# First attention layer: causal mask moved from Pool to the Vector engine, fourth power redivided between the two, TensorE job order rearranged

A Trainium2 kernel in raw Bass, reviewed for correctness before it was run.

## The reference

~~~python
import numpy as np
import jax
import jax.numpy as jnp
def _softmax(x, axis=-1):
    return jax.nn.softmax(x, axis=axis)
def _gelu(x):
    return jax.nn.gelu(x, approximate=True)
def _silu(x):
    return jax.nn.silu(x)
def _sigmoid(x):
    return jax.nn.sigmoid(x)
def _layernorm(x, axis=-1, eps=1e-05):
    m = jnp.mean(x, axis=axis, keepdims=True)
    v = jnp.var(x, axis=axis, keepdims=True)
    return (x - m) / jnp.sqrt(v + eps)
def _scatter_add(tgt, idx, src, axis=0):
    return tgt.at[idx].add(src)
def _segment_sum(src, seg, n):
    return jax.ops.segment_sum(src, seg, n)
kernel_name = 'mk_seq_postln_d2_jaxref_r8_158de6'
def setup_inputs(seed: int=0):
    np.random.seed(seed)
    _w = jnp.asarray
    def _L0_attn_setup():
        import jax, jax.numpy as jnp
        import numpy as np
        N_HEAD = 16
        POWER = 4
        key = jax.random.key(seed)
        k0, k1, k2 = jax.random.split(key, 3)
        B, T, C = (2, 256, 128)
        x = jax.random.normal(k0, (B, T, C), dtype=jnp.float32)
        W_attn = jax.random.normal(k1, (C, 3 * C), dtype=jnp.float32) * 0.02
        b_attn = jnp.zeros((3 * C,), dtype=jnp.float32)
        W_proj = jax.random.normal(k2, (C, C), dtype=jnp.float32) * 0.02
        b_proj = jnp.zeros((C,), dtype=jnp.float32)
        score_gain = jnp.asarray(4.0, dtype=jnp.float32)
        return {'x': x, 'W_attn': W_attn, 'b_attn': b_attn, 'W_proj': W_proj, 'b_proj': b_proj, 'score_gain': score_gain}
    _L0_attn_in = _L0_attn_setup()
    def _L0_ffn_setup():
        import jax, jax.numpy as jnp
        import numpy as np
        E = 16
        F_C = 2.0
        D = 128
        I = 4 * D
        IS = 2 * D
        B, S = (4, 128)
        key = jax.random.key(seed)
        ks = jax.random.split(key, 8)
        w = 0.02
        return {'hidden_states': jax.random.normal(ks[0], (B, S, D), dtype=jnp.float32), 'gate_w': jax.random.normal(ks[1], (E, D), dtype=jnp.float32) * w, 'Wg': jax.random.normal(ks[2], (E, I, D), dtype=jnp.float32) * w, 'Wu': jax.random.normal(ks[3], (E, I, D), dtype=jnp.float32) * w, 'Wd': jax.random.normal(ks[4], (E, D, I), dtype=jnp.float32) * w, 'Sg': jax.random.normal(ks[5], (IS, D), dtype=jnp.float32) * w, 'Su': jax.random.normal(ks[6], (IS, D), dtype=jnp.float32) * w, 'Sd': jax.random.normal(ks[7], (D, IS), dtype=jnp.float32) * w}
    _L0_ffn_in = _L0_ffn_setup()
    def _L1_attn_setup():
        import math
        import jax, jax.numpy as jnp
        import numpy as np
        D_MODEL = 128
        N_HEADS = 16
        D_K = D_MODEL // N_HEADS
        D_C = 32
        B, S = (2, 256)
        key = jax.random.key(seed)
        ks = jax.random.split(key, 7)
        sd = lambda fan_in: 1.0 / math.sqrt(fan_in)
        return {'x': jax.random.normal(ks[0], (B, S, D_MODEL), dtype=jnp.float32), 'W_dq': jax.random.uniform(ks[1], (D_MODEL, D_C), minval=-sd(D_MODEL), maxval=sd(D_MODEL), dtype=jnp.float32), 'W_uq': jax.random.uniform(ks[2], (D_C, N_HEADS * D_K), minval=-sd(D_C), maxval=sd(D_C), dtype=jnp.float32), 'W_dkv': jax.random.uniform(ks[3], (D_MODEL, D_C), minval=-sd(D_MODEL), maxval=sd(D_MODEL), dtype=jnp.float32), 'W_uk': jax.random.uniform(ks[4], (D_C, N_HEADS * D_K), minval=-sd(D_C), maxval=sd(D_C), dtype=jnp.float32), 'W_uv': jax.random.uniform(ks[5], (D_C, N_HEADS * D_K), minval=-sd(D_C), maxval=sd(D_C), dtype=jnp.float32), 'W_o': jax.random.uniform(ks[6], (N_HEADS * D_K, D_MODEL), minval=-sd(N_HEADS * D_K), maxval=sd(N_HEADS * D_K), dtype=jnp.float32)}
    _L1_attn_in = _L1_attn_setup()
    def _L1_ffn_setup():
        import jax, jax.numpy as jnp
        import numpy as np
        B, S, D, F, E, K = (4, 256, 128, 256, 8, 2)
        key = jax.random.key(seed)
        k0, k1, k2, k3, k4 = jax.random.split(key, 5)
        sD = 1.0 / np.sqrt(D).astype(np.float32)
        sF = 1.0 / np.sqrt(F).astype(np.float32)
        return {'hidden_states': jax.random.normal(k0, (B, S, D), jnp.float32), 'Wg': jax.random.normal(k1, (D, E), jnp.float32) * sD, 'W1': jax.random.normal(k2, (E, D, F), jnp.float32) * sD, 'W3': jax.random.normal(k3, (E, D, F), jnp.float32) * sD, 'W2': jax.random.normal(k4, (E, F, D), jnp.float32) * sF}
    _L1_ffn_in = _L1_ffn_setup()
    _d = {'L0_attn_x': _L0_attn_in['x'], 'L0_attn_W_attn': _L0_attn_in['W_attn'], 'L0_attn_b_attn': _L0_attn_in['b_attn'], 'L0_attn_W_proj': _L0_attn_in['W_proj'], 'L0_attn_b_proj': _L0_attn_in['b_proj'], 'L0_attn_score_gain': _L0_attn_in['score_gain'], 'L0_ffn_gate_w': _L0_ffn_in['gate_w'], 'L0_ffn_Wg': _L0_ffn_in['Wg'], 'L0_ffn_Wu': _L0_ffn_in['Wu'], 'L0_ffn_Wd': _L0_ffn_in['Wd'], 'L0_ffn_Sg': _L0_ffn_in['Sg'], 'L0_ffn_Su': _L0_ffn_in['Su'], 'L0_ffn_Sd': _L0_ffn_in['Sd'], 'L1_attn_W_dq': _L1_attn_in['W_dq'], 'L1_attn_W_uq': _L1_attn_in['W_uq'], 'L1_attn_W_dkv': _L1_attn_in['W_dkv'], 'L1_attn_W_uk': _L1_attn_in['W_uk'], 'L1_attn_W_uv': _L1_attn_in['W_uv'], 'L1_attn_W_o': _L1_attn_in['W_o'], 'L1_ffn_Wg': _L1_ffn_in['Wg'], 'L1_ffn_W1': _L1_ffn_in['W1'], 'L1_ffn_W3': _L1_ffn_in['W3'], 'L1_ffn_W2': _L1_ffn_in['W2']}
    _x0 = _d['L0_attn_x']
    _d['L0_attn_x'] = jax.random.normal(jax.random.fold_in(jax.random.key(seed), 1), (2, 1024, 128), dtype=_x0.dtype)
    del _x0
    return _d
def reference(L0_attn_x, L0_attn_W_attn, L0_attn_b_attn, L0_attn_W_proj, L0_attn_b_proj, L0_attn_score_gain, L0_ffn_gate_w, L0_ffn_Wg, L0_ffn_Wu, L0_ffn_Wd, L0_ffn_Sg, L0_ffn_Su, L0_ffn_Sd, L1_attn_W_dq, L1_attn_W_uq, L1_attn_W_dkv, L1_attn_W_uk, L1_attn_W_uv, L1_attn_W_o, L1_ffn_Wg, L1_ffn_W1, L1_ffn_W3, L1_ffn_W2):
    def _L0_attn_ref(x, W_attn, b_attn, W_proj, b_proj, score_gain):
        import jax, jax.numpy as jnp
        import numpy as np
        N_HEAD = 16
        POWER = 4
        B, T, C = x.shape
        H = N_HEAD
        D = C // H
        qkv = x @ W_attn + b_attn
        q, k, v = jnp.split(qkv, 3, axis=-1)
        to_heads = lambda t: t.reshape(B, T, H, D).transpose(0, 2, 1, 3)
        q, k, v = (to_heads(q), to_heads(k), to_heads(v))
        s = jnp.einsum('bhtd,bhsd->bhts', q, k)
        s = s - s.mean(axis=-1, keepdims=True)
        mad = jnp.abs(s).mean(axis=-1, keepdims=True) + 1e-06
        s = s / mad * score_gain
        causal = jnp.tril(jnp.ones((T, T), dtype=bool))
        s = jnp.where(causal[None, None], s, jnp.asarray(-1000.0, s.dtype))
        r = jnp.maximum(s, 0.0) ** POWER
        att = r / (r.sum(axis=-1, keepdims=True) + 1e-06)
        y = jnp.einsum('bhts,bhsd->bhtd', att, v)
        y = y.transpose(0, 2, 1, 3).reshape(B, T, C)
        return y @ W_proj + b_proj
    def _L0_ffn_ref(hidden_states, gate_w, Wg, Wu, Wd, Sg, Su, Sd):
        import jax, jax.numpy as jnp
        import numpy as np
        E = 16
        F_C = 2.0
        D = 128
        I = 4 * D
        IS = 2 * D
        B, S = (4, 128)
        b, s, d = hidden_states.shape
        T = b * s
        C = int(T * F_C / E)
        flat_x = hidden_states.reshape(T, d)
        logits = flat_x @ gate_w.T
        scores = jax.nn.softmax(logits, axis=-1).T
        topk_weight, topk_idx = jax.lax.top_k(scores, C)
        xg = flat_x[topk_idx]
        g = jnp.einsum('ecd,eid->eci', xg, Wg)
        u = jnp.einsum('ecd,eid->eci', xg, Wu)
        h = jax.nn.gelu(g, approximate=False) * u
        eo = jnp.einsum('eci,edi->ecd', h, Wd)
        eo = eo * topk_weight[..., None]
        flat_out = jnp.zeros_like(flat_x).at[topk_idx.reshape(-1)].add(eo.reshape(-1, d))
        out = flat_out.reshape(b, s, d)
        sg = hidden_states @ Sg.T
        su = hidden_states @ Su.T
        shared = jax.nn.gelu(sg, approximate=False) * su @ Sd.T
        return out + shared
    def _L1_attn_ref(x, W_dq, W_uq, W_dkv, W_uk, W_uv, W_o):
        import math
        import jax, jax.numpy as jnp
        import numpy as np
        D_MODEL = 128
        N_HEADS = 16
        D_K = D_MODEL // N_HEADS
        D_C = 32
        B, S = (2, 256)
        Bx, Sx, _ = x.shape
        c_q = x @ W_dq
        Q = (c_q @ W_uq).reshape(Bx, Sx, N_HEADS, D_K)
        c_kv = x @ W_dkv
        K = (c_kv @ W_uk).reshape(Bx, Sx, N_HEADS, D_K)
        V = (c_kv @ W_uv).reshape(Bx, Sx, N_HEADS, D_K)
        scores = jnp.einsum('bqhd,bkhd->bhqk', Q, K) / math.sqrt(D_K)
        causal = jnp.tril(jnp.ones((Sx, Sx), dtype=bool))
        scores = jnp.where(causal, scores, -jnp.inf)
        attn = jax.nn.softmax(scores, axis=-1)
        out = jnp.einsum('bhqk,bkhd->bqhd', attn, V).reshape(Bx, Sx, N_HEADS * D_K)
        return out @ W_o
    def _L1_ffn_ref(hidden_states, Wg, W1, W3, W2):
        import jax, jax.numpy as jnp
        import numpy as np
        B, S, D, F, E, K = (4, 256, 128, 256, 8, 2)
        b, s, d = hidden_states.shape
        e = Wg.shape[1]
        x = hidden_states.reshape(-1, d)
        t = x.shape[0]
        gates = jax.nn.softmax(x @ Wg, axis=-1)
        top_g, top_i = jax.lax.top_k(gates, K)
        top_g = top_g / top_g.sum(axis=-1, keepdims=True)
        w = jnp.zeros((t, e), x.dtype).at[jnp.arange(t)[:, None], top_i].add(top_g)
        gate_h = jax.nn.silu(jnp.einsum('td,edf->etf', x, W1))
        up = jnp.einsum('td,edf->etf', x, W3)
        y = jnp.einsum('etf,efd->etd', gate_h * up, W2)
        out = jnp.einsum('te,etd->td', w, y)
        return out.reshape(b, s, d)
    x = L0_attn_x
    x = _layernorm(x + _L0_attn_ref(x, L0_attn_W_attn, L0_attn_b_attn, L0_attn_W_proj, L0_attn_b_proj, L0_attn_score_gain), axis=-1)
    x = _layernorm(x + _L0_ffn_ref(x, L0_ffn_gate_w, L0_ffn_Wg, L0_ffn_Wu, L0_ffn_Wd, L0_ffn_Sg, L0_ffn_Su, L0_ffn_Sd), axis=-1)
    x = _layernorm(x + _L1_attn_ref(x, L1_attn_W_dq, L1_attn_W_uq, L1_attn_W_dkv, L1_attn_W_uk, L1_attn_W_uv, L1_attn_W_o), axis=-1)
    x = _layernorm(x + _L1_ffn_ref(x, L1_ffn_Wg, L1_ffn_W1, L1_ffn_W3, L1_ffn_W2), axis=-1)
    return x
_drawn_inputs = setup_inputs
def setup_inputs(seed=0):
    import zlib
    import numpy as np
    out = dict(_drawn_inputs(seed))
    spreads = {'L0_attn_b_attn': (0.0, 0.1), 'L0_attn_b_proj': (0.0, 0.1)}
    factors = {'L0_ffn_gate_w': 5.746,
     'L0_ffn_Wg': 7.765,
     'L0_ffn_Wu': 4.384,
     'L0_ffn_Wd': 4.185,
     'L1_attn_W_dq': 3.147,
     'L1_attn_W_uq': 3.197,
     'L1_attn_W_uk': 3.568}
    for name, (base, spread) in spreads.items():
        noise = np.random.default_rng([zlib.crc32(name.encode()), seed]).standard_normal(out[name].shape)
        drawn = base * np.exp(spread * noise) if base else spread * noise
        out[name] = jnp.asarray(drawn.astype(out[name].dtype))
    for name, factor in factors.items():
        out[name] = (out[name] * factor).astype(out[name].dtype)
    return out
~~~

## The kernel before

This version passed the check below.

Parts that the change does not touch are left out, as marked.

~~~python
from contextlib import ExitStack
import concourse.bass as bass
from concourse import mybir
F32 = mybir.dt.float32
BF16 = mybir.dt.bfloat16
F16 = mybir.dt.float16
I32 = mybir.dt.int32
U32 = mybir.dt.uint32
ALU = mybir.AluOpType
ACT = mybir.ActivationFunctionType
AX = mybir.AxisListType
P = 128
B = 2
T = 1024
NT = B * T // P
KT = T // P
H = 16
D = P // H
HQ = 4
NQ = B * H // HQ
BANK = 512
REP = 3
ROWS = REP * REP * D
VW = 32
EPS_LN = 1e-5
STEPS = [(0,)] + [(kt, KT - kt) for kt in range(1, KT // 2)] + [(KT // 2,)]
NS = len(STEPS)
def pieces(s):
    out, at = [], 0
    for kt in STEPS[s]:
        out.append((kt, at, T - kt * P))
        at += T - kt * P
    return out, at
def cut(lo, hi, edges):
    out, at = [], lo
    while at < hi:
        nxt = min(hi, ((at - edges) // BANK + 1) * BANK + edges)
        out.append((at, nxt))
        at = nxt
    return out
def score_cuts(s):
    return [(kt, a, b, kt * P + a - at) for kt, at, n in pieces(s)[0] for a, b in cut(at, at + n, 0)]
def value_cuts(s):
    return [(kt, at + qa - kt * P, qa, qb) for kt, at, n in pieces(s)[0] for qa, qb in cut(kt * P, T, 0)]
def spread(main, extra):
    out, done = [], 0
    for n, item in enumerate(main):
        out.append(item)
        upto = len(extra) * (n + 1) // len(main)
        out += extra[done:upto]
        done = upto
    return out + extra[done:]
TAIL = [(i, hh) for i in range(KT - 1) for hh in range(HQ)]
TAIL_AT = [len(TAIL) * s // NS for s in range(NS + 1)]
def step_jobs(s):
    return spread([("c", hh) for hh in range(HQ)], [("u", n) for n in range(TAIL_AT[s], TAIL_AT[s + 1])])
E0 = 16
I0 = 4 * P
CAP = 2 * B * T // E0
NH = CAP // P
IS = 2 * P
EB = P // E0
XW = P + E0
E1 = 8
TOP = 2
F1 = 2 * P
DC = 32
MROWS = ROWS + REP
NEG = -1e30
CH = B * T // BANK
CT = BANK // P
SCORE_BITS = 30
MAX_JOBS = [((0, CT * 2, 2), [(0, 0, P), (4, BANK, P)]), ((1, CT * 2, 2), [(1, 0, 2 * P), (5, BANK, 2 * P)]),
# ... lines 74 to 76 left out
MAX = [(hh, n) for hh in range(HQ) for n in range(len(MAX_JOBS))]
MAX_AT = [len(MAX) * s // NS for s in range(NS + 1)]
def build(nc, a, out):
    with ExitStack() as whole:
        def sem(name):
            return whole.enter_context(nc.semaphore(name))
        def dram(name, shape, dt):
            return nc.dram_tensor(name, shape, dt, kind="Internal").ap()
        def sb(name, shape, dt, scope=whole):
            return scope.enter_context(nc.sbuf_tensor(name, shape, dt))
# ... lines 87 to 94 left out
        causal_ps = [whole.enter_context(nc.psum_tensor(f"causal_ps{i}", [P, T], F32)) for i in range(2)]
        tail_ps = whole.enter_context(nc.psum_tensor("tail_ps", [P, T], F32))
        acc_ps = whole.enter_context(nc.psum_tensor("acc_ps", [P, T], F32))
        banks = [t[:, h * BANK:(h + 1) * BANK] for t in (causal_ps[0], causal_ps[1], tail_ps, acc_ps)
                 for h in range(2)]
        X = sb("X", [P, NT, P], F32)
        XT = sb("XT", [P, NT * P], F32)
        Y = sb("Y", [P, B, KT, P], F32)
        ident = sb("ident", [P, P], F32)
        Z = sb("Z", [P, NT, P], F32)
# ... lines 105 to 109 left out
        YT = sb("YT", [P, 2, BANK], F32)
        A = ExitStack()
# ... lines 112 to 120 left out
        QS = sb("QS", [P, 2, HQ, T], BF16, A)
        KS = sb("KS", [P, 2, HQ, T], BF16, A)
        VS = sb("VS", [P, 2, KT, HQ * VW], F32, A)
# ... lines 124 to 168 left out
        M = ExitStack()
# ... lines 170 to 175 left out
        S = sb("S", [P, NT, E0], F32, M)
# ... lines 177 to 179 left out
        SC = sb("SC", [P, 2, P], F32, M)
# ... lines 181 to 216 left out
        G = sb("G", [P, 4, NH, XW], F32, M)
        w_tok = sb("w_tok", [P, 4, NH], F32, M)
        GT = sb("GT", [P, 2, CAP], F32, M)
# ... lines 220 to 226 left out
        N = ExitStack()
# ... lines 228 to 230 left out
        QM = sb("QM", [P, 2, HQ, T], BF16, N)
        KM = sb("KM", [P, 2, HQ, T], BF16, N)
        QE = sb("QE", [P, 2, HQ, T], BF16, N)
        KE = sb("KE", [P, 2, HQ, T], BF16, N)
        VE = sb("VE", [P, 2, KT, HQ * VW], F32, N)
        EX = sb("EX", [P, 2, HQ, T], F32, N)
# ... lines 237 to 250 left out
        F = ExitStack()
        gate1 = sb("gate1", [P, E1], F32, F)
        GG = sb("GG", [P, NT, E1], F32, F)
# ... lines 254 to 258 left out
        GW = sb("GW", [P, NT, E1], F32, F)
        WT = sb("WT", [P, E1, NT], F32, F)
# ... lines 261 to 360 left out
        def _(sp):
            sp.dma_start(w_attn[:, :], a["w_attn"]).then_inc(w_in, 16)
            sp.dma_start(XT[:, 0:T], a["xT"][:, 0:T]).then_inc(xT_in[0], 16)
            sp.dma_start(b_cols[:, :], a["b_cols"]).then_inc(w_in, 16)
            sp.dma_start(b_v[:, :], a["b_attn"][2 * P:3 * P].unsqueeze(0).broadcast_to([P, P])).then_inc(w_in, 16)
            sp.dma_start(w_proj[:, :], a["w_proj"]).then_inc(w_in, 16)
            sp.dma_start(YT[:, 0, 0:P], a["b_proj"].unsqueeze(0).broadcast_to([P, P])).then_inc(w_in, 16)
            sp.dma_start(gain[:, :], a["gain"].broadcast_to([P, 1])).then_inc(w_in, 16)
            sp.dma_start(XT[:, T:2 * T], a["xT"][:, T:2 * T]).then_inc(xT_in[1], 16)
            sp.dma_start(X[:, :, :], a["x"].rearrange("(i p) c -> p i c", p=P)).then_inc(x_in, 16)
            for m in range(2 * B):
                b = m // 2
                for n in range(REP):
                    sp.wait_ge(part_done, REP * m + n + 1)
                    dst = k_rows[b * P:(b + 1) * P, :, n, :] if m % 2 else q_rows[b * P:(b + 1) * P, n, :, :]
                    sp.dma_start(dst, pt[n][:, :].unsqueeze(1).broadcast_to([P, REP, T])).then_inc(part_out[n], 16)
                if m % 2:
                    sp.wait_ge(v_sb, b + 1)
# ... lines 379 to 431 left out
            for m in range(2 * B):
                b = m // 2
                for n in range(REP):
                    sp.wait_ge(partE, REP * m + n + 1)
                    dst = k_rows[b * P:(b + 1) * P, :, n, :] if m % 2 else q_rows[b * P:(b + 1) * P, n, :, :]
                    sp.dma_start(dst, ptE[n][:, :].unsqueeze(1).broadcast_to([P, REP, T])).then_inc(partE_out[n], 16)
                if m % 2:
                    sp.wait_ge(vE_sb, b + 1)
# ... lines 440 to 500 left out
        def _(pe):
# ... lines 502 to 520 left out
            def causal(g, par, s, hh):
                at_least(pe, relu_done, HQ * NS * g + HQ * s + hh - 1)
                for kt, c0, c1, q0 in score_cuts(s):
                    mm = pe.matmul(causal_ps[hh % 2][:, c0:c1], KS[0:ROWS, par, hh, kt * P:(kt + 1) * P],
                                   QS[0:ROWS, par, hh, q0:q0 + c1 - c0], start=True, stop=True)
                mm.then_inc(causal_full, 1)
            def tail(g, par, n):
# ... lines 528 to 535 left out
                mm.then_inc(tail_full, 1)
            def sums(g, par, s, powered):
                rp, cuts = (par + s) % 2, value_cuts(s)
                def group(k):
                    kt, c0, qa, qb = cuts[k]
                    if k == 0 and powered:
                        pe.wait_ge(fourth_pool, NS * g + s + 1)
                        pe.wait_ge(fourth_dve, NS * g + s + 1)
                    if k == 0 and not powered:
                        pe.wait_ge(relu_done, HQ * NS * g + HQ * (s + 1))
                        if s == 0:
                            at_least(pe, acc_out, g)
                    for hh in range(HQ):
                        src, w = (R4, VS[:, par, kt, hh * VW:(hh + 1) * VW]) if powered else (R1, sum_sel[:, :])
                        last = powered and kt == STEPS[-2 if qb <= BANK else -1][0]
                        mm = pe.matmul(acc_ps[hh * VW:(hh + 1) * VW, qa:qb], w,
                                       src[:, rp, hh, c0:c0 + qb - qa],
                                       start=(kt == 0 and not powered), stop=last, tile_position=(0, hh * VW))
                    if k == len(cuts) - 1:
                        mm.then_inc(step_summed if powered else relu_summed, 1)
                return [lambda k=k: group(k) for k in range(len(cuts))]
            def turn(g):
                pe.wait_ge(acc_out, g + 1)
                for i in range(KT):
                    mm = pe.transpose(tail_ps[:, i * P:(i + 1) * P], Ysb[:, i * P:(i + 1) * P], ident[:, :])
                mm.then_inc(turned, 1)
            def quad(g, k, par, first=False):
                pe.wait_ge(stack_in[par], 16 * 3 * (k + 1))
                for s in range(NS):
                    if s == 3 and not first:
                        pe.wait_ge(tail_done, len(TAIL) * g + TAIL_AT[3])
                        turn(g - 1)
                    back = []
                    if s != 1 and not (first and s == 0):
                        back += sums(g, par, s - 1, False) if s else sums(g - 1, 1 - par, NS - 1, False)
                    if not (first and s < 2):
                        back += sums(g, par, s - 2, True) if s >= 2 else sums(g - 1, 1 - par, NS - 2 + s, True)
                    jobs = [(lambda kind=kind, n=n: causal(g, par, s, n) if kind == "c" else tail(g, par, n))
                            for kind, n in step_jobs(s)]
                    if s == 1:
                        for job in spread(jobs, back) + sums(g, par, 0, False):
                            job()
                    else:
                        for job in spread(jobs, back):
                            job()
            quad(0, 0, 0, first=True)
            with pe.Fori(0, NQ // 2 - 1) as j:
                quad(2 * j + 1, j, 1)
                quad(2 * j + 2, j + 1, 0)
            quad(NQ - 1, NQ // 2 - 1, 1)
            for job in (sums(NQ - 1, 1, NS - 1, False) + sums(NQ - 1, 1, NS - 2, True)
                        + sums(NQ - 1, 1, NS - 1, True)):
                job()
            pe.wait_ge(tail_done, len(TAIL) * NQ)
            turn(NQ - 1)
            def project(layer):
                pe.wait_ge(e_normed if layer else normed, NQ)
                for n in range(CH + 1):
                    if n < CH:
                        at_least(pe, yt_sb, CH * layer + n - 1)
                        for i in range(CT):
                            t = n * CT + i
# ... lines 598 to 601 left out
                    if n:
                        pe.wait_ge(yt_sb, CH * layer + n)
                        at_least(pe, z_sb, CH * layer + n - 2 if n > 2 else 0)
                        for i in range(CT):
                            mm = pe.matmul(banks[2 + (n - 1) % 2][:, i * P:(i + 1) * P],
# ... lines 607 to 646 left out
            pe.wait_ge(found, 1)
            pe.transpose(banks[1][:, 0:P], thr[:, 0:1].bitcast(F32).broadcast_to([P, P]), ident[:, :]
                         ).then_inc(thr_full, 1)
            pe.wait_ge(marked, 2)
# ... lines 651 to 789 left out
            def turn_exp(g):
# ... lines 791 to 793 left out
                mm.then_inc(e_turned, 1)
            def run_all(jobs):
                for job in jobs:
                    job()
# ... lines 798 to 802 left out
            for g in range(2):
# ... lines 804 to 807 left out
                turn_max(g)
            def exp_quad(g, k, par, with_max, first=False):
                pe.wait_ge(exp_in[par], 16 * 4 * (k + 1))
                if with_max:
# ... lines 812 to 818 left out
                if with_max:
                    pe.wait_ge(max_done, len(MAX) * (g + 3))
                    turn_max(g + 2)
                if not first:
                    pe.wait_ge(m_sb, g + 3 if with_max else NQ)
                    at_least(pe, e_normed, g - 1)
                    turn_exp(g - 1)
            exp_quad(0, 0, 0, True, first=True)
            exp_quad(1, 0, 1, True)
            with pe.Fori(1, NQ // 2 - 1) as j:
                exp_quad(2 * j, j, 0, True)
                exp_quad(2 * j + 1, j, 1, True)
            exp_quad(NQ - 2, NQ // 2 - 1, 0, False)
            exp_quad(NQ - 1, NQ // 2 - 1, 1, False)
            run_all(exp_sums(NQ - 1, 1, NS - 1))
            pe.wait_ge(e_normed, NQ - 1)
# ... lines 835 to 844 left out
            KF = F1 // P
            def ffn_up(e, k, n, first):
                for m in range(KF):
                    c = CH * KF * e + KF * n + m
                    ring = (KF * n + m) % 2
                    if not (first and n == 0):
                        pe.wait_ge(f_hid, c - 1)
                    for w, o in ((w1, 0), (w3, 1)):
# ... lines 853 to 855 left out
            def ffn_down(e, k, n, first):
                pe.wait_ge(f_hid, CH * KF * e + KF * (n + 1))
                if not (first and n < 2):
                    pe.wait_ge(f_acc, CH * e + n - 1)
                for i in range(CT):
# ... lines 861 to 864 left out
            def ffn_two(e, kk, first):
                for k in range(2):
# ... lines 867 to 869 left out
                    for n in range(CH):
                        if n + 1 < CH:
                            ffn_up(e + k, k, n + 1, False)
                        ffn_down(e + k, k, n, first_k)
            ffn_two(0, 0, True)
            with pe.Fori(1, E1 // 2) as j:
                ffn_two(2 * j, j, False)
        @block.scalar
        def _(act):
            for m in range(2 * B):
                for n in range(REP):
                    act.wait_ge(rest_done, REP * m + n + 1)
                    if m > 0:
                        act.wait_ge(part_out[n], 16 * m)
                    act.activation(pt[n][:, :], proj[:, m, :], ACT.Copy).then_inc(part_done, 1)
            def causal(g, par, s, hh):
                rp, width = (par + s) % 2, pieces(s)[1]
                act.wait_ge(causal_full, HQ * NS * g + HQ * s + hh + 1)
                if hh == 0:
                    at_least(act, relu_summed, NS * g + s - 1)
                    at_least(act, square_done, NS * g + s - 1)
                act.activation(R1[:, rp, hh, 0:width], causal_ps[hh % 2][:, 0:width], ACT.Relu).then_inc(relu_done, 1)
            def tail(g, par, n):
                i, hh = TAIL[n]
                if n == 0:
                    at_least(act, normed, g - 1)
                act.wait_ge(tail_full, len(TAIL) * g + n + 1)
                if n > 0 or not isinstance(g, int) or g > 0:
                    act.wait_ge(tail_done, len(TAIL) * g + n)
                act.activation(junk[:, 0:T - (i + 1) * P], tail_ps[:, 0:T - (i + 1) * P], ACT.Relu,
                               accum_out=tails[:, par, i, hh:hh + 1]).then_inc(tail_done, 1)
            def evacuate(g):
                act.wait_ge(step_summed, NS * (g + 1))
                at_least(act, turned, g)
                act.activation(Ysb[:, :], acc_ps[:, :], ACT.Copy).then_inc(acc_out, 1)
            def quad(g, par, first=False):
                for s in range(NS):
                    for kind, n in step_jobs(s):
                        if kind == "c":
                            causal(g, par, s, n)
                        else:
                            tail(g, par, n)
                    if s == 1 and not first:
                        evacuate(g - 1)
            for n in range(REP):
# ... lines 915 to 921 left out
            def project(layer):
                for n in range(CH):
                    act.wait_ge(yt_full, CH * layer + n + 1)
                    at_least(act, out_full, CH * layer + n - 1 if n > 1 else 0)
                    act.activation(YT[:, n % 2, :], banks[n % 2], ACT.Copy).then_inc(yt_sb, 1)
            def deviation(layer):
# ... lines 928 to 944 left out
            def gelu_expert(j, k):
                for m in range(I0 // P):
                    act.wait_ge(up_full, 16 * j + 4 * k + m + 1)
                    if k > 0 or not isinstance(j, int) or j > 0:
                        act.wait_ge(hid_done, 16 * j + 4 * k + m - 3)
                    act.activation(act_e[:, m, :], banks[2 + m][:, 0:CAP], ACT.Gelu).then_inc(gelu_done, 1)
# ... lines 951 to 973 left out
            def exp_evacuate(g):
                act.wait_ge(exp_summed, NS * (g + 1))
                at_least(act, e_turned, g)
                act.activation(Esb[:, :], acc_ps[:, :], ACT.Copy).then_inc(e_out, 1)
            def exp_quad(g, par, first=False):
                for s in range(NS):
                    for hh in range(HQ):
# ... lines 981 to 998 left out
            KF = F1 // P
            def silus(e, first):
                for c in range(CH * KF):
                    act.wait_ge(f_up, CH * KF * e + c + 1)
                    if not (first and c < 2):
                        act.wait_ge(f_hid, CH * KF * e + c - 1)
                    act.activation(act_f[:, c % 2, :], banks[2 * (c % 2)], ACT.Silu).then_inc(f_act, 1)
            silus(0, True)
            with act.Fori(1, E1) as e:
                silus(e, False)
            deviation(3)
        @block.vector
        def _(dve):
            chained = [0]
            def link(ins):
                ins.then_inc(dve_chain, 1)
                chained[0] += 1
                dve.wait_ge(dve_chain, chained[0])
# ... lines 1017 to 1030 left out
            for m in range(2 * B):
                f = proj[:, m, :]
                dve.wait_ge(proj_full, m + 1)
                if m % 2 == 0:
# ... lines 1035 to 1037 left out
                    dve.tensor_scalar(f, f, 1.0, None, ALU.mult).then_inc(rest_done, 1)
                else:
                    dve.tensor_scalar(f, causal_ps[1][:, :], b_cols[:, 1:2], 0.0, ALU.add, ALU.add,
                                      accum_out=gain_tmp[:, :]).then_inc(proj_sb, 1)
                    dve.wait_ge(proj_sb, m + 1)
                    link(dve.tensor_scalar(nrm[:, 0, 0:1], gain_tmp[:, :], -1.0 / T, None, ALU.mult))
                    dve.tensor_scalar(f, f, nrm[:, 0, 0:1], None, ALU.add).then_inc(rest_done, 1)
                for n in range(REP - 1):
                    dve.wait_ge(part_done, REP * m + n + 1)
                    dve.tensor_tensor(f, f, pt[n][:, :], ALU.subtract).then_inc(rest_done, 1)
                if m % 2:
                    b = m // 2
                    dve.wait_ge(v_full, b + 1)
                    at_least(dve, v_out, 16 * (NQ // B) * b)
                    for i in range(KT):
                        ins = dve.tensor_tensor(vx[:, i, :, 0:D],
                                                tail_ps[:, i * P:(i + 1) * P].rearrange("p (h d) -> p h d", d=D),
                                                b_v[:, :].rearrange("p (h d) -> p h d", d=D), ALU.add)
                    ins.then_inc(v_sb, 1)
            dve.wait_ge(v_out, 16 * NQ)
            dve.wait_ge(v_sb, B)
            def square(g, par, s):
                rp, width = (par + s) % 2, pieces(s)[1]
                at_least(dve, step_summed, NS * g + s - 1)
                for h0 in (0, 2):
                    dve.wait_ge(relu_done, HQ * NS * g + HQ * s + h0 + 2)
                    ins = dve.tensor_tensor(R4[:, rp, h0:h0 + 2, 0:width], R1[:, rp, h0:h0 + 2, 0:width],
                                            R1[:, rp, h0:h0 + 2, 0:width], ALU.mult)
                ins.then_inc(square_done, 1)
            def fourth(g, par, s):
                rp, width = (par + s) % 2, pieces(s)[1]
                dve.wait_ge(mask_done, NS * g + s + 1)
                dve.tensor_tensor(R4[:, rp, HQ - 1, 0:width], R4[:, rp, HQ - 1, 0:width],
                                  R4[:, rp, HQ - 1, 0:width], ALU.mult).then_inc(fourth_dve, 1)
            def y_of(k, par):
                heads = slice(HQ * D * k, HQ * D * (k + 1)) if isinstance(k, int) else bass.ds(k * (HQ * D), HQ * D)
                return Y[:, par, :, heads].rearrange("p i (h d) -> p i h d", d=D)
            def before(k, par):
                return (k, 0) if par else (k - 1, 1)
            def normalise(k, par):
                got = tail_ps[:, :].rearrange("p (i h w) -> p i h w", i=KT, w=VW)
                g = 2 * k + par
                sums, z, z2, z4, den, w = [nrm[:, n, :].rearrange("p (i h) -> p i h", h=HQ) for n in range(6)]
                dve.wait_ge(turned, g + 1)
                def then(ins):
                    ins.then_inc(dve_chain, 1)
                    step[0] += 1
                    dve.wait_ge(dve_chain, base + per * g + step[0])
                base, per, step = chained[0], 7, [0]
                then(dve.tensor_tensor(sums, got[:, :, :, D + 1], tails[:, par, :, :], ALU.add))
                then(dve.tensor_scalar(z, sums, 2.0 / T, 1e-6, ALU.mult, ALU.add))
                then(dve.tensor_scalar(z, z, gain_inv[:, 0:1], None, ALU.mult))
                then(dve.tensor_tensor(z2, z, z, ALU.mult))
                then(dve.tensor_tensor(z4, z2, z2, ALU.mult))
                then(dve.scalar_tensor_tensor(den, z4, 1e-6, got[:, :, :, D], ALU.mult, ALU.add))
                then(dve.reciprocal(w, den))
                dve.tensor_tensor(y_of(k, par), got[:, :, :, 0:D],
                                  w.unsqueeze(3).broadcast_to([P, KT, HQ, D]), ALU.mult).then_inc(normed, 1)
            def quad(k, par, first=False):
                g = 2 * k + par
                for s in range(NS):
                    if s == 3 and not first:
                        normalise(*before(k, par))
                    square(g, par, s)
                    if s > 0:
                        fourth(g, par, s - 1)
                    elif not first:
                        fourth(g - 1, 1 - par, NS - 1)
            quad(0, 0, first=True)
            with dve.Fori(0, NQ // 2 - 1) as j:
                quad(j, 1)
                quad(j + 1, 0)
            quad(NQ // 2 - 1, 1)
            fourth(NQ - 1, 1, NS - 1)
            normalise(NQ // 2 - 1, 1)
            chained[0] += 7 * NQ
            def residual(layer):
                for n in range(CH):
                    dve.wait_ge(out_full, CH * layer + n + 1)
                    dve.tensor_tensor(Z[:, n * CT:(n + 1) * CT, :], X[:, n * CT:(n + 1) * CT, :],
                                      banks[2 + n % 2].rearrange("p (i d) -> p i d", d=P), ALU.add).then_inc(z_sb, 1)
            def layer_norm(layer):
                for i in range(NT):
                    dve.bn_stats(stats[:, i, :], Z[:, i, :]).then_inc(ln_stat, 1)
                for i in range(NT):
                    dve.wait_ge(ln_stat, NT * layer + i + 1)
                    ins = dve.bn_aggr(mean_var[:, i, :], stats[:, i, :])
                ins.then_inc(ln_var, 1)
                dve.wait_ge(ln_std, layer + 1)
                dve.reciprocal(spread_sb[:, 1, :], spread_sb[:, 0, :]).then_inc(ln_rec, 1)
                dve.wait_ge(ln_rec, layer + 1)
                dve.wait_ge(ln_var, layer + 1)
                for i in range(NT):
                    ins = dve.tensor_scalar(X[:, i, :], Z[:, i, :], mean_var[:, i, 0:1], spread_sb[:, 1, i:i + 1],
                                            ALU.subtract, ALU.mult)
                ins.then_inc(ln_x, 1)
            dve.wait_ge(res_in, 1)
            residual(0)
# ... lines 1136 to 1139 left out
            link(dve.tensor_reduce(row1[:, :], got, AX.X, ALU.max))
            dve.tensor_tensor(S[:, :, :], got, row1[:, :].unsqueeze(2).broadcast_to([P, NT, E0]),
                              ALU.subtract).then_inc(row_max, 1)
            dve.wait_ge(exps, 1)
            link(dve.tensor_reduce(row2[:, :], S[:, :, :], AX.X, ALU.add))
            link(dve.reciprocal(row3[:, :], row2[:, :]))
            dve.tensor_tensor(S[:, :, :], S[:, :, :], row3[:, :].unsqueeze(2).broadcast_to([P, NT, E0]),
                              ALU.mult).then_inc(probs, 1)
            for n in range(CH):
# ... lines 1149 to 1212 left out
            for q in range(2):
# ... lines 1214 to 1216 left out
                for h in range(NH):
                    ins = dve.tensor_tensor(turned_l[:, q, h, :, :], own_hi[:, :, :],
                                            lists[:, q, h * 8:(h + 1) * 8].unsqueeze(1).broadcast_to([P, 16, 8]),
                                            ALU.mult)
            ins.then_inc(list_sb, 1)
            dve.wait_ge(idx_full, 1)
            dve.tensor_copy(idx[:, :, :].rearrange("p (q e) h -> p q h e", q=2),
# ... lines 1224 to 1239 left out
            def weigh(j, k):
# ... lines 1241 to 1243 left out
                for h in range(NH):
                    ins = dve.tensor_scalar(out_e[:, k % 2, h, :], banks[6 + k % 2][:, h * P:(h + 1) * P],
                                            w_tok[:, k, h:h + 1], None, ALU.mult)
                ins.then_inc(out_sb, 1)
            def four_experts(j):
                take_tokens(j, 0)
# ... lines 1250 to 1291 left out
            def parts_of_max(g, par):
# ... lines 1293 to 1300 left out
                src = tail_ps[0:HQ * KT, 0:P]
                def then(n, ins):
                    ins.then_inc(m_chain, 1)
                    dve.wait_ge(m_chain, 4 * g + n)
                then(1, dve.tensor_copy(mparts[:, 0, :], src))
# ... lines 1306 to 1309 left out
            def exp_normalise(k, par):
# ... lines 1311 to 1316 left out
                dve.tensor_tensor(y_of(k, par), got[:, :, :, 0:D],
                                  d3.unsqueeze(3).broadcast_to([P, KT, HQ, D]), ALU.mult).then_inc(e_normed, 1)
            for g in range(2):
                for n in range(len(MAX)):
                    row_max_of(g, g, n)
                parts_of_max(g, g)
            def max_quad(k, par, first=False):
                g = 2 * k + par
                for n in range(len(MAX)):
# ... lines 1326 to 1341 left out
            link(dve.tensor_reduce(rowF[:, 0, :], got1, AX.X, ALU.max))
            dve.tensor_tensor(GG[:, :, :], got1, rowF[:, 0, :].unsqueeze(2).broadcast_to([P, NT, E1]),
                              ALU.subtract).then_inc(f_max, 1)
            dve.wait_ge(f_exp, 1)
            link(dve.tensor_reduce(rowF[:, 1, :], GG[:, :, :], AX.X, ALU.add))
            link(dve.reciprocal(rowF[:, 2, :], rowF[:, 1, :]))
            link(dve.tensor_tensor(GG[:, :, :], GG[:, :, :], rowF[:, 2, :].unsqueeze(2).broadcast_to([P, NT, E1]), ALU.mult))
            dve.wait_ge(masks0, 6)
            for i0 in range(0, NT, 4):
                mine = GG[:, i0:i0 + 4, :].unsqueeze(3).broadcast_to([P, 4, E1, E1])
                other = GG[:, i0:i0 + 4, :].unsqueeze(2).broadcast_to([P, 4, E1, E1])
                dve.tensor_tensor(cmp_a[:, i0:i0 + 4, :, :], other, mine, ALU.is_gt)
                link(dve.tensor_tensor(cmp_b[:, i0:i0 + 4, :, :], other, mine, ALU.is_equal))
            low = lower[:, :, :].unsqueeze(1).broadcast_to([P, NT, E1, E1])
            link(dve.tensor_tensor(cmp_b[:, :, :, :], cmp_b[:, :, :, :], low, ALU.mult))
            link(dve.tensor_tensor(cmp_a[:, :, :, :], cmp_a[:, :, :, :], cmp_b[:, :, :, :], ALU.add))
# ... lines 1358 to 1361 left out
            link(dve.tensor_tensor(WT[:, :, :], GW[:, :, :].rearrange("p i e -> p e i"),
                                   rowF[:, 1, :].unsqueeze(1).broadcast_to([P, E1, NT]), ALU.mult))
            link(dve.tensor_copy(Z[:, :, :], X[:, :, :]))
            dve.nop().then_inc(f_max, 1)
            KF = F1 // P
            def hidden1(e, n, first):
                for m in range(KF):
                    c = KF * n + m
                    dve.wait_ge(f_act, CH * KF * e + c + 1)
                    if m == 0 and not (first and n < 2):
                        dve.wait_ge(f_y, CH * e + n - 1)
                    dve.tensor_tensor(hid_f[:, n % 2, m, :], act_f[:, c % 2, :], banks[2 * (c % 2) + 1],
                                      ALU.mult).then_inc(f_hid, 1)
            def add_up(e, n, first):
                dve.wait_ge(f_y, CH * e + n + 1)
                if not first:
                    dve.wait_ge(f_acc, CH * e + n - 3)
                for i in range(CT):
                    t = n * CT + i
                    w = WT[:, 0, t:t + 1] if isinstance(e, int) else WT[:, bass.ds(e, 1), t:t + 1].rearrange("p o t -> p (o t)")
                    ins = dve.scalar_tensor_tensor(Z[:, t, :], banks[4 + n % 2][:, i * P:(i + 1) * P], w, Z[:, t, :],
                                                   ALU.mult, ALU.add)
                ins.then_inc(f_acc, 1)
            def expert1(e, first):
                hidden1(e, 0, first)
                for n in range(CH):
                    if n + 1 < CH:
                        hidden1(e, n + 1, first)
                    add_up(e, n, first)
            expert1(0, True)
            with dve.Fori(1, E1) as e:
                expert1(e, False)
            dve.wait_ge(f_acc, CH * E1)
            layer_norm(3)
        @block.gpsimd
        def _(pool):
            pool.wait_ge(consts, 1)
            pool.affine_select(out=ident[:, :], in_=ident[:, :], compare_op=ALU.is_equal, fill=0.0, base=0,
                               pattern=[[-1, P]], channel_multiplier=1).then_inc(consts, 1)
            pool.memset(upto[:, :], 1.0).then_inc(upto_ready, 1)
            pool.wait_ge(upto_ready, 1)
            pool.affine_select(out=upto[:, :], in_=upto[:, :], compare_op=ALU.is_ge, fill=0.0, base=0,
                               pattern=[[1, P]], channel_multiplier=-1).then_inc(upto_ready, 1)
            pool.wait_ge(upto_ready, 2)
            def quad(g, par):
                for s in range(NS):
                    rp, width = (par + s) % 2, pieces(s)[1]
                    pool.wait_ge(square_done, NS * g + s + 1)
                    for kt, at, _ in pieces(s)[0]:
                        ins = pool.tensor_tensor(R4[:, rp, :, at:at + P], R4[:, rp, :, at:at + P],
                                                 upto[:, :].unsqueeze(1).broadcast_to([P, HQ, P]), ALU.mult)
                    ins.then_inc(mask_done, 1)
                    pool.wait_ge(mask_done, NS * g + s + 1)
                    pool.tensor_tensor(R4[:, rp, 0:HQ - 1, 0:width], R4[:, rp, 0:HQ - 1, 0:width],
                                       R4[:, rp, 0:HQ - 1, 0:width], ALU.mult).then_inc(fourth_pool, 1)
            pool.wait_ge(x_in, 16)
            pool.wait_ge(w_in, 16 * 6)
            pool.tensor_tensor(X[:, :, :], X[:, :, :], YT[:, 0, 0:P].unsqueeze(1).broadcast_to([P, NT, P]),
                               ALU.add).then_inc(res_in, 1)
            with pool.Fori(0, NQ // 2) as j:
                quad(2 * j, 0)
                quad(2 * j + 1, 1)
            pool.wait_ge(normed, NQ)
            def link(n, ins):
                ins.then_inc(pool_chain, 1)
                pool.wait_ge(pool_chain, n)
            pool.iota(iota_i[:, :], pattern=[[0, P // E0], [1, E0]], base=0, channel_multiplier=0)
            link(1, pool.memset(same_e[:, :], 0.0))
            for o in range(-(P // E0) + 1, P // E0):
                link(o + 8 + 1, pool.affine_select(out=same_e[:, :], in_=same_e[:, :], compare_op=ALU.not_equal, fill=1.0,
                                                   base=o * E0, pattern=[[-1, P]], channel_multiplier=1))
            link(17, pool.memset(own_e[:, :, :], 1.0))
            pool.affine_select(out=before_e[:, :], in_=same_e[:, :], compare_op=ALU.is_gt, fill=0.0, base=0,
# ... lines 1435 to 1455 left out
            def gather(e, k):
                src = idx[:, e, :] if isinstance(e, int) else idx[:, bass.ds(e, 1), :].rearrange("p o h -> p (o h)")
                pool.tensor_copy(idx_in[:, k, :], src).then_inc(idx_ready, 1)
                return 1
# ... lines 1460 to 1464 left out
            def scatter(j, k):
                e = 4 * j + k
                src = idx[:, e, :] if isinstance(e, int) else idx[:, bass.ds(e, 1), :].rearrange("p o h -> p (o h)")
                pool.tensor_copy(idx_out[:, k, :], src).then_inc(idx_ready, 1)
                pool.wait_ge(idx_ready, 4 + (8 * j if not isinstance(j, int) or j < 3 else 24) + scat_at(j, k))
                pool.wait_ge(out_sb, e + 1)
                if not (isinstance(e, int) and e == 0):
                    pool.wait_ge(scattered, 16 * NH * e)
                carry_waits()
# ... lines 1474 to 1477 left out
            ORDER = [("g", 0), ("g", 1), ("s", 0), ("g", 2), ("s", 1), ("g", 3), ("s", 2), ("s", 3)]
            def scat_at(j, k):
                order = ORDER if not isinstance(j, int) or j < 3 else [o for o in ORDER if o[0] == "s"]
                return order.index(("s", k)) + 1
            pool.wait_ge(idx_sb, 1)
# ... lines 1483 to 1513 left out
_INS = {
# ... lines 1515 to 1540 left out
def kernel(**inputs):
# ... lines 1542 to 1546 left out
    for name, (source, lay) in _INS.items():
        arr = _np.ascontiguousarray(lay(_np.asarray(inputs[source])))
        arrays[f"in_{name}"] = arr
        aps[name] = nc.dram_tensor(f"in_{name}", arr.shape, mybir.dt.from_np(arr.dtype), kind="ExternalInput").ap()
    out = nc.dram_tensor("out_x", (B * T, P), F32, kind="ExternalOutput").ap()
# ... lines 1552 to 1555 left out
~~~

## The change

The change shortens the chain from the squared scores to the powered sums in the first attention layer. The Vector engine now squares and masks two heads at a time, so Pool no longer masks and starts its fourth powers after the first half. The new table `POOL_HEADS` gives Pool two or three of the four heads in each step, and the Vector engine does the rest in the same step instead of one step later. TensorE takes the powered sums after the first two jobs of a step and spreads the plain sums over the remaining jobs.

~~~diff
--- before.py
+++ after.py
@@ -24,8 +24,9 @@
 VW = 32
 EPS_LN = 1e-5
 STEPS = [(0,)] + [(kt, KT - kt) for kt in range(1, KT // 2)] + [(KT // 2,)]
 NS = len(STEPS)
+POOL_HEADS = [3, 2, 3, 2, 3]
 def pieces(s):
     out, at = [], 0
     for kt in STEPS[s]:
         out.append((kt, at, T - kt * P))
@@ -567,17 +568,18 @@
                         turn(g - 1)
                     back = []
                     if s != 1 and not (first and s == 0):
                         back += sums(g, par, s - 1, False) if s else sums(g - 1, 1 - par, NS - 1, False)
+                    fourths = []
                     if not (first and s < 2):
-                        back += sums(g, par, s - 2, True) if s >= 2 else sums(g - 1, 1 - par, NS - 2 + s, True)
+                        fourths = sums(g, par, s - 2, True) if s >= 2 else sums(g - 1, 1 - par, NS - 2 + s, True)
                     jobs = [(lambda kind=kind, n=n: causal(g, par, s, n) if kind == "c" else tail(g, par, n))
                             for kind, n in step_jobs(s)]
                     if s == 1:
-                        for job in spread(jobs, back) + sums(g, par, 0, False):
+                        for job in jobs[:2] + fourths + jobs[2:] + sums(g, par, 0, False):
                             job()
                     else:
-                        for job in spread(jobs, back):
+                        for job in jobs[:2] + fourths + spread(jobs[2:], back):
                             job()
             quad(0, 0, 0, first=True)
             with pe.Fori(0, NQ // 2 - 1) as j:
                 quad(2 * j + 1, j, 1)
@@ -886,9 +888,9 @@
                 rp, width = (par + s) % 2, pieces(s)[1]
                 act.wait_ge(causal_full, HQ * NS * g + HQ * s + hh + 1)
                 if hh == 0:
                     at_least(act, relu_summed, NS * g + s - 1)
-                    at_least(act, square_done, NS * g + s - 1)
+                    at_least(act, square_done, 2 * (NS * g + s - 1))
                 act.activation(R1[:, rp, hh, 0:width], causal_ps[hh % 2][:, 0:width], ACT.Relu).then_inc(relu_done, 1)
             def tail(g, par, n):
                 i, hh = TAIL[n]
                 if n == 0:
@@ -1055,21 +1057,26 @@
                                                 b_v[:, :].rearrange("p (h d) -> p h d", d=D), ALU.add)
                     ins.then_inc(v_sb, 1)
             dve.wait_ge(v_out, 16 * NQ)
             dve.wait_ge(v_sb, B)
+            dve.wait_ge(upto_ready, 2)
             def square(g, par, s):
                 rp, width = (par + s) % 2, pieces(s)[1]
                 at_least(dve, step_summed, NS * g + s - 1)
                 for h0 in (0, 2):
                     dve.wait_ge(relu_done, HQ * NS * g + HQ * s + h0 + 2)
-                    ins = dve.tensor_tensor(R4[:, rp, h0:h0 + 2, 0:width], R1[:, rp, h0:h0 + 2, 0:width],
-                                            R1[:, rp, h0:h0 + 2, 0:width], ALU.mult)
-                ins.then_inc(square_done, 1)
+                    dve.tensor_tensor(R4[:, rp, h0:h0 + 2, 0:width], R1[:, rp, h0:h0 + 2, 0:width],
+                                      R1[:, rp, h0:h0 + 2, 0:width], ALU.mult).then_inc(square_done, 1)
+                    dve.wait_ge(square_done, 2 * NS * g + 2 * s + h0 // 2 + 1)
+                    for kt, at, _ in pieces(s)[0]:
+                        ins = dve.tensor_tensor(R4[:, rp, h0:h0 + 2, at:at + P], R4[:, rp, h0:h0 + 2, at:at + P],
+                                                upto[:, :].unsqueeze(1).broadcast_to([P, 2, P]), ALU.mult)
+                    ins.then_inc(mask_done, 1)
             def fourth(g, par, s):
-                rp, width = (par + s) % 2, pieces(s)[1]
-                dve.wait_ge(mask_done, NS * g + s + 1)
-                dve.tensor_tensor(R4[:, rp, HQ - 1, 0:width], R4[:, rp, HQ - 1, 0:width],
-                                  R4[:, rp, HQ - 1, 0:width], ALU.mult).then_inc(fourth_dve, 1)
+                rp, width, h0 = (par + s) % 2, pieces(s)[1], POOL_HEADS[s]
+                dve.wait_ge(mask_done, 2 * NS * g + 2 * s + 2)
+                dve.tensor_tensor(R4[:, rp, h0:HQ, 0:width], R4[:, rp, h0:HQ, 0:width],
+                                  R4[:, rp, h0:HQ, 0:width], ALU.mult).then_inc(fourth_dve, 1)
             def y_of(k, par):
                 heads = slice(HQ * D * k, HQ * D * (k + 1)) if isinstance(k, int) else bass.ds(k * (HQ * D), HQ * D)
                 return Y[:, par, :, heads].rearrange("p i (h d) -> p i h d", d=D)
             def before(k, par):
@@ -1098,18 +1105,14 @@
                 for s in range(NS):
                     if s == 3 and not first:
                         normalise(*before(k, par))
                     square(g, par, s)
-                    if s > 0:
-                        fourth(g, par, s - 1)
-                    elif not first:
-                        fourth(g - 1, 1 - par, NS - 1)
+                    fourth(g, par, s)
             quad(0, 0, first=True)
             with dve.Fori(0, NQ // 2 - 1) as j:
                 quad(j, 1)
                 quad(j + 1, 0)
             quad(NQ // 2 - 1, 1)
-            fourth(NQ - 1, 1, NS - 1)
             normalise(NQ // 2 - 1, 1)
             chained[0] += 7 * NQ
             def residual(layer):
                 for n in range(CH):
@@ -1401,20 +1404,17 @@
             pool.memset(upto[:, :], 1.0).then_inc(upto_ready, 1)
             pool.wait_ge(upto_ready, 1)
             pool.affine_select(out=upto[:, :], in_=upto[:, :], compare_op=ALU.is_ge, fill=0.0, base=0,
                                pattern=[[1, P]], channel_multiplier=-1).then_inc(upto_ready, 1)
-            pool.wait_ge(upto_ready, 2)
             def quad(g, par):
                 for s in range(NS):
                     rp, width = (par + s) % 2, pieces(s)[1]
-                    pool.wait_ge(square_done, NS * g + s + 1)
-                    for kt, at, _ in pieces(s)[0]:
-                        ins = pool.tensor_tensor(R4[:, rp, :, at:at + P], R4[:, rp, :, at:at + P],
-                                                 upto[:, :].unsqueeze(1).broadcast_to([P, HQ, P]), ALU.mult)
-                    ins.then_inc(mask_done, 1)
-                    pool.wait_ge(mask_done, NS * g + s + 1)
-                    pool.tensor_tensor(R4[:, rp, 0:HQ - 1, 0:width], R4[:, rp, 0:HQ - 1, 0:width],
-                                       R4[:, rp, 0:HQ - 1, 0:width], ALU.mult).then_inc(fourth_pool, 1)
+                    for h0, h1 in ((0, 2), (2, POOL_HEADS[s])):
+                        if h0 < h1:
+                            pool.wait_ge(mask_done, 2 * NS * g + 2 * s + h0 // 2 + 1)
+                            ins = pool.tensor_tensor(R4[:, rp, h0:h1, 0:width], R4[:, rp, h0:h1, 0:width],
+                                                     R4[:, rp, h0:h1, 0:width], ALU.mult)
+                    ins.then_inc(fourth_pool, 1)
             pool.wait_ge(x_in, 16)
             pool.wait_ge(w_in, 16 * 6)
             pool.tensor_tensor(X[:, :, :], X[:, :, :], YT[:, 0, 0:P].unsqueeze(1).broadcast_to([P, NT, P]),
                                ALU.add).then_inc(res_in, 1)
~~~

## The check

The check is the build for the chip, then a run in the instruction-level simulator with its race detector on. The run must end, and the outputs must be finite and agree with the reference within bounds. The ways it can end:

A. it passes
B. a data race: two accesses to the same memory (SBUF, PSUM or DRAM) that nothing orders, a PSUM bank conflict among them
C. a semaphore race: a wait that different increments can meet, or an increment or clear that is not ordered with a wait and can change what the wait sees
D. deadlock or hang: instructions wait on each other for ever, whether the build finds the cycle, the simulator stops, or the run times out
E. NaN or inf turns up in an output or on the way
F. wrong values: finite, but they differ from the reference by more than the check allows
G. a read of memory that was never written or still holds another tile's data, or an access out of bounds
H. the build refuses the kernel: no space, an operand or instruction that the hardware rules do not allow, or a check of the builder such as low-precision accumulation
I. the chip stops the program with an error

## The review, before the run

Notation: `KT` = 8, so `NS` = 5 and `NQ` = 8. Let k = 5g+s be the global step. `POOL_HEADS` has five entries, one per step.

**Semaphore counts.**
- `square_done` now rises by two per step. The Vector engine waits for `2 * NS * g + 2 * s + h0 // 2 + 1`, that is 2k+1 and 2k+2, which match its own increments.
- ACT waits for `2 * (NS * g + s - 1)`, so both halves of step k-2 are squared before `R1` of that parity is rewritten.
- `mask_done` rises by two per step, from the Vector engine only. Pool waits for 2k+1 for heads 0:2 and 2k+2 for head 2. `fourth` waits for 2k+2.
- `fourth_pool` and `fourth_dve` still rise once per step, so PE's `NS * g + s + 1` holds. With `POOL_HEADS[s]` = 2 the second Pool range is skipped and `ins` is the first instruction.

**R4.**
- Square, mask and fourth on the Vector engine are separated by waits on `square_done` and `mask_done`. The Trainium skill's VectorE page says a same-engine read after write needs such a wait.
- Pool's heads 0:2 and the Vector engine's heads 2:4 are disjoint. In the fourth power, 0:h and h:4 are disjoint too.
- `at_least(dve, step_summed, NS * g + s - 1)` orders reuse behind PE's read of step k-2, which waited for both fourth-power semaphores.
- Pool increments only on its last instruction. The old mask loop did the same over two pieces, and the Vector engine read both pieces, so the check already accepts this form.

**upto.** The new `dve.wait_ge(upto_ready, 2)` covers the Vector engine's reads. Pool dropped its own wait, but anything it does after its first `mask_done` wait follows that Vector wait. Pool reaches both increments after `consts`, before any dependence on the quads, so there is no cycle.

**acc_ps order.**
- Powered sums of k-2 now precede plain sums of k-1. `start` is set only by plain step 0, whose two cuts cover both banks.
- Bank 0 stops at powered kt=3 in step 3. Plain step 4, now issued after it in every quad but the last, touches only columns 512:1024.
- Bank 1 stops at powered kt=4, issued at s=1 of the next quad, after that plain step.
- The next `start` still waits for `acc_out`, and all jobs of s=1 are issued before it, so ACT can reach `evacuate`.

**Deadlock.**
- `step_jobs` begins c0, u0, so at step k PE issues these and then waits for the fourth power of k-2.
- That needs only the ReLUs of k-2 and powered sums of k-4, issued in PE step k-2.
- Square k needs powered sums of k-2. PE issues those after c0 and u0, and their inputs come before square k in Vector order.
- ACT's c0 needs plain sums of k-2, issued in PE step k-1.
- At s=3 `turn(g - 1)` comes before the jobs. `normalise` now follows `fourth(g, 2)`, which waits only for masks already issued.
- At the end the last quad runs `fourth` inside its own step, so the removed trailing call is accounted for.

**Shapes and numerics.** The mask has shape [128, 2, 128] with `upto` broadcast over heads, using the same diagonal slices as before. The products are unchanged. If `sum_sel` and the padded V columns fill separate rows, as the readout at `D` and `D + 1` suggests, the new accumulation order adds only zeros differently and should not disturb later routing.

**Least trust.** The omitted loads of `QS`, `KS` and `VS` deserve it. `step_summed` for k-2 used to land after all jobs of step k and now lands after c0 and u0. A reload gated on an intermediate count would overtake later causal jobs. `VS` itself needs the count of a complete quad, which is issued in the next quad's s=1, so a shared gate would be safe. An omitted wait on the doubled `square_done` or `mask_done` would also be met early, but none is visible.

Chances: A 88%, B 4%, C 2%, D 2%, E 0.5%, F 1.5%, G 0.5%, H 1%, I 0.5%.

Forecast: A.

## The result

The version passed the check.

## An earlier try

An earlier version of this change failed with a data race:

~~~text
RaceCondition: Single-core race (core 0)
READ(upto) without proper synchronization with prior op WRITE(upto) which is Pool instruction #8, but this READ is only synchronized with Pool instructions through #6.
Prior Instruction I-8629 :  PL TensorScalarAffineSelect wait:S[upto_ready]>=1 out=[dt.float32@upto_set:[[128, 128], [1, 128]]] in=[R[Pool_zero], dt.float32@upto_set:[[128, 128], [1, 128]]] base=0 pattern=[[1, 128]] channel_multiplier=-1 compare_op=AluOpType.is_ge fill_value=nan  update:S[upto_ready]++1
Current Instruction I-6398 : DVE TensorTensor wait:S[square_done]>=1 out=[dt.float32@R4_set:[[8192, 128], [1024, 2], [1, 128]]] in=[dt.float32@R4_set:[[8192, 128], [1024, 2], [1, 128]], dt.float32@upto_set:[[128, 128], [0, 2], [1, 128]]] op=AluOpType.mult  update:S[mask_done]++1
  Fil
~~~

From that version to this one:

~~~diff
--- before.py
+++ after.py
@@ -1052,18 +1052,19 @@
                     dve.wait_ge(v_full, b + 1)
                     at_least(dve, v_out, 16 * (NQ // B) * b)
                     for i in range(KT):
                         ins = dve.tensor_tensor(vx[:, i, :, 0:D],
                                                 tail_ps[:, i * P:(i + 1) * P].rearrange("p (h d) -> p h d", d=D),
                                                 b_v[:, :].rearrange("p (h d) -> p h d", d=D), ALU.add)
                     ins.then_inc(v_sb, 1)
             dve.wait_ge(v_out, 16 * NQ)
             dve.wait_ge(v_sb, B)
+            dve.wait_ge(upto_ready, 2)
             def square(g, par, s):
                 rp, width = (par + s) % 2, pieces(s)[1]
                 at_least(dve, step_summed, NS * g + s - 1)
                 for h0 in (0, 2):
                     dve.wait_ge(relu_done, HQ * NS * g + HQ * s + h0 + 2)
                     dve.tensor_tensor(R4[:, rp, h0:h0 + 2, 0:width], R1[:, rp, h0:h0 + 2, 0:width],
                                       R1[:, rp, h0:h0 + 2, 0:width], ALU.mult).then_inc(square_done, 1)
                     dve.wait_ge(square_done, 2 * NS * g + 2 * s + h0 // 2 + 1)
                     for kt, at, _ in pieces(s)[0]:
@@ -1398,19 +1399,18 @@
         @block.gpsimd
         def _(pool):
             pool.wait_ge(consts, 1)
             pool.affine_select(out=ident[:, :], in_=ident[:, :], compare_op=ALU.is_equal, fill=0.0, base=0,
                                pattern=[[-1, P]], channel_multiplier=1).then_inc(consts, 1)
             pool.memset(upto[:, :], 1.0).then_inc(upto_ready, 1)
             pool.wait_ge(upto_ready, 1)
             pool.affine_select(out=upto[:, :], in_=upto[:, :], compare_op=ALU.is_ge, fill=0.0, base=0,
                                pattern=[[1, P]], channel_multiplier=-1).then_inc(upto_ready, 1)
-            pool.wait_ge(upto_ready, 2)
             def quad(g, par):
                 for s in range(NS):
                     rp, width = (par + s) % 2, pieces(s)[1]
                     for h0, h1 in ((0, 2), (2, POOL_HEADS[s])):
                         if h0 < h1:
                             pool.wait_ge(mask_done, 2 * NS * g + 2 * s + h0 // 2 + 1)
                             ins = pool.tensor_tensor(R4[:, rp, h0:h1, 0:width], R4[:, rp, h0:h1, 0:width],
                                                      R4[:, rp, h0:h1, 0:width], ALU.mult)
                     ins.then_inc(fourth_pool, 1)
~~~

## Which parts matter

Each of these was run through the same check:

- the change without its part at lines 890 to 1059 (from `at_least(act, square_done, NS * g + s - 1)`) of the kernel before: failed with a data race ("RaceCondition: Single-core race (core 0) / READ(upto) without proper synchronization with prior op WRITE(upto) which is Pool instruction #8, but this READ is only synchronized with Pool instructions through #6. / Prior Instruction I-8609 :  PL TensorScalarAffineSelect wait:S[upto_ready]>=1 out=[dt.float32@upto_set:[[128, 128], [1, 128]]] in=[R[Pool_zero], dt.float32@upto_set:[[128, 128], [1, 128]]] base=0 pattern=[[1, 128]] channel_multiplier=-1 compare_op=AluOpType.is_ge fill_value=nan  update:S[upto_ready]++1")
- the change without its part at lines 1064 to 1071 (from `ins = dve.tensor_tensor(R4[:, rp, h0:h0 + 2, 0:width], R1[:, rp, h0:h0`) of the kernel before: deadlocked ("DeadlockException: Deadlock detected! / simulate(): machine quiescent with 11 timeline(s) still parked — deadlock: /   core 0 I-4836: parked on SemWait { wait: SyncWait { sync_type: semaphore, id: 127, ant_name: Some("square_done"), wait_mode: sem_ge_imm, wait_value: Some(2), wait_reg: None }, receive_overhead_ns: 8 }")
- the change without its part at lines 1405 to 1416 (from `pool.wait_ge(upto_ready, 2)`) of the kernel before: failed with a data race ("RaceCondition: Single-core race (core 0) / READ(R4) without proper synchronization with prior op WRITE(R4) which is DVE instruction #46, but this READ is only synchronized with DVE instructions through #45. / Prior Instruction I-6399 : DVE TensorTensor wait:S[square_done]>=1 out=[dt.float32@R4_set:[[8192, 128], [1024, 2], [1, 128]]] in=[dt.float32@R4_set:[[8192, 128], [1024, 2], [1, 128]], dt.float32@upto_set:[[128, 128], [0, 2], [1, 128]]] op=AluOpType.mult  update:S[mask_done]++1")

## Why

**`upto`, now read by a second engine.** Pool writes it with `memset` and then `affine_select`, each raising `upto_ready`. Before the change Pool also read it, so `pool.wait_ge(upto_ready, 2)` on Pool was enough for the mask. The change makes the Vector engine the reader. The earlier try kept the wait on Pool and failed with a race between the Vector mask's `READ(upto)` and Pool's `affine_select`. The passing version places `dve.wait_ge(upto_ready, 2)` before `square` is defined. The run without lines 890 to 1059 fails with the same race. A semaphore wait on one engine does not by itself order another engine's read: the reader has to wait too, or wait for something that engine does after its own wait, as Pool now does through `mask_done`.

**Squares and masks.** Write k = 5g+s for the global step. Each half of `square` raises `square_done`, waits for 2k+1 or 2k+2, masks its heads and raises `mask_done`. Pool waits for 2k+1 before heads 0:2 and, where it takes head 2, for 2k+2. `fourth` waits for 2k+2.

With the old Pool block, `pool.wait_ge(square_done, NS * g + s + 1)` asks for 1 at step 0. The first square alone meets it. Pool then reads `R4` before the Vector mask of heads 0:2 is ordered, which is the reported race.

With the old `square` and `fourth` bodies, the Vector order is `square` of step 0, which raises `square_done` to 1, then `fourth` of step 0, which waits for `mask_done` to reach 1. The new Pool block waits for `mask_done` too and never raises it, so nobody does. The square of step 1 lies behind that `fourth`. ACT, in step 2 at `hh == 0`, needs 2 * (2 - 1) = 2 on `square_done`. That matches the parked wait in the message.

**`R1` reuse.** `at_least(act, square_done, 2 * (NS * g + s - 1))` asks for both halves of step k-2. Left at the old value it would ask for 2 at k = 3, which step 0 alone supplies, although step 1 is the last reader of that parity. The run without this line also lacked the `upto` wait and stopped on `upto`, so this slip by itself is not run.

**`R4` into TensorE.** Each engine raises its fourth-power semaphore once per step, and PE waits for both. `POOL_HEADS[s]` is the boundary in both places, so heads 0:h and h:4 are disjoint. Different numbers in the two places would leave a head unpowered or touched twice (not run).

**TensorE order.** Powered sums of k-2 follow the first two jobs of step k. They need `fourth` of k-2, which the Vector engine finishes before square k; square k in turn needs those sums. So the wait chain goes back in time. At s=1 all jobs precede `sums(g, par, 0, False)`, whose wait for `acc_out` needs ACT to finish its jobs of that step and reach `evacuate`.

**Accumulation.** `start` occurs only in plain step 0. Bank 0 of `acc_ps` is stopped by powered kt=3, and the plain step 4, now issued after it in every quad but the last, writes only columns 512 to 1024. Bank 1 is stopped by powered kt=4, after plain step 4.

**Not settled.** No run isolates the TensorE reordering, the move of `fourth` into its own step, or the ACT wait. The whole passed, so each is at least compatible with the check.

## On a chip

The pass does not show that the new division of work pays on a chip: the Trainium skill's SBUF page says a Vector instruction with two SBUF inputs and a GpSimd instruction that reads SBUF contend for a shared port, and the second to issue is blocked entirely. In the code the Vector squares, masks and fourth powers and the Pool fourth powers are all of that kind, so overlap between the two engines may be lost; no chip run or timing is shown.

## The review in hindsight

The forecast was right. The step that decided it was naming `dve.wait_ge(upto_ready, 2)` as the cover for the Vector engine's reads of `upto`; the earlier try and the run without lines 890 to 1059 both fail exactly there. The counts for `square_done` and `mask_done`, worked out as 2k+1 and 2k+2, are the ones the other two runs break.

The review gave least trust to the loads of `QS`, `KS` and `VS`, which are not printed. The diff does not edit them, but it makes `step_summed` land earlier, so the doubt was a fair one, and the pass shows no fault there. The failures shown, all of other versions, sit on handoffs that the diff moves and that the review had checked: `upto`, `square_done` and `mask_done`. The review also said rightly what the new ACT wait covers; what the unscaled wait would have let through is worked out above and was not run by itself.

## What to carry to other kernels

When an operation moves from one engine to another, list every operand it reads, constants included, and find what orders the new engine's read of each; a wait that stays on the old engine does not by itself order the new reader. When a semaphore changes how often or by whom it is raised, recheck every wait on it in the same edit and put in the numbers of the first steps. A wait left on the old scale can be met too early and give a race, and a wait whose producer was removed can give a deadlock.
